# A change to a kernel

A Trainium2 kernel in raw Bass. Each change is traced through the code before it is run; then its result is given, and at the end why.

## The inputs

The reference program's inputs, by name, type and shape:

~~~text
L0_attn_x: float32 [2, 512, 512]
L0_attn_Wq: float32 [512, 512]
L0_attn_Wk: float32 [512, 128]
L0_attn_Wv: float32 [512, 128]
L0_attn_Wo: float32 [512, 512]
L0_ffn_w1q: float32 [1376, 128]
L0_ffn_a1: float32 [2, 512]
L0_ffn_b1: float32 [1376, 2]
L0_ffn_w3q: float32 [1376, 128]
L0_ffn_a3: float32 [2, 512]
L0_ffn_b3: float32 [1376, 2]
L0_ffn_w2q: float32 [512, 344]
L0_ffn_a2: float32 [2, 1376]
L0_ffn_b2: float32 [512, 2]
L1_attn_wq: float32 [512, 4096]
L1_attn_wk: float32 [512, 1024]
L1_attn_wv: float32 [512, 1024]
L1_attn_wo: float32 [4096, 512]
L1_ffn_w_gate_up: float32 [2752, 512]
L1_ffn_w_down: float32 [512, 1376]
~~~

## The kernel

This version passes the check below. Parts that the changes do not touch are left out, as marked.

~~~python
from contextlib import ExitStack
import concourse.bass as bass
from concourse import mybir
F32 = mybir.dt.float32
F32R = mybir.dt.float32r
BF16 = mybir.dt.bfloat16
ALU = mybir.AluOpType
ACT = mybir.ActivationFunctionType
AX_X = mybir.AxisListType.X
P = 128
B, T, D = 2, 512, 512
KT = D // P
NT = B * T // P
QT = T // P
NG, HPG = 8, 4
# ... lines 16 to 25 left out
class LayerNorm:
    RING = 3
    INVERSES = 5
    def __init__(self, nc, m, ctx, name, banks, folded=False, fresh=False, stats=False, first=0, count=NT, ring=RING,
                 row=None, turns=None, wrap=NT, to=None, parted=None):
        sb = lambda n, shape: ctx.enter_context(nc.sbuf_tensor(f"{name}_{n}", shape, F32))
        sem = lambda n: m.once(nc.alloc_semaphore(f"{name}_{n}"))
        self.nc, self.m, self.folded, self.fresh = nc, m, folded, fresh
        self.first, self.count, self.ring, self.wrap = first, count, ring, wrap
        self.parted = parted or [range(first, first + count)]
# ... lines 36 to 57 left out
    def scales(self, dve):
        self.variances(dve)
        self.inverses(dve)
    def variances(self, dve, part=0):
        nc, m = self.nc, self.m
        tiles = self.parted[part]
        if self.stats:
            for t in tiles:
                if self.fresh:
                    dve.wait_ge(m.x_loaded[t], 16)
                last = nc.vector.bn_stats(m.stats[:, t, :], m.x[:, t, :])
            self.link(dve, last)
        for t in tiles:
            last = nc.vector.bn_aggr(self.mv[:, t, :], m.stats[:, t, :])
        self.link(dve, last)
        self.link(dve, nc.vector.tensor_scalar(self.mine(self.ve, part), self.mine(self.mv[:, :, 1], part), EPS, None, ALU.add))
        assert self.steps == self.moments + part * (self.moments + self.INVERSES)
    def inverses(self, dve, part=0):
        nc = self.nc
        ve, sd, y0, y1, y2, rstd = (self.mine(x, part) for x in (self.ve, self.sd, self.y0, self.y1, self.y2, self.rstd))
        dve.wait_ge(self.root, part + 1)
        self.link(dve, nc.vector.reciprocal(y0, sd))
        self.link(dve, nc.vector.tensor_tensor(y1, y0, y0, ALU.mult))
        self.link(dve, nc.vector.tensor_tensor(y2, y1, ve, ALU.mult))
        self.link(dve, nc.vector.tensor_scalar(y1, y2, -0.5, 1.5, ALU.mult, ALU.add))
        self.link(dve, nc.vector.tensor_tensor(rstd, y0, y1, ALU.mult))
    def all_tiles(self):
        return range(self.first, self.first + self.count)
# ... lines 86 to 88 left out
    def parts(self, dve):
        self.scales(dve)
        self.rows(dve, 0)
        self.rows(dve, 1)
        for t in range(self.count):
            if t + 2 < self.count:
                self.rows(dve, t + 2)
            self.low(dve, t)
    def rows(self, dve, t):
        nc, m = self.nc, self.m
        n = self.ring
        if t >= n:
            dve.wait_ge(self.turned, t - n + 1)
        x = self.first + t
        made = nc.vector.tensor_scalar(self.row[:, t % self.ring, :], m.x[:, x, :], self.mv[:, x, 0:1],
                                       self.rstd[:, x:x + 1], ALU.subtract, ALU.mult)
        if self.folded:
            made.then_inc(self.row_made, 1)
            dve.wait_ge(self.row_made, t + 1)
            made = nc.vector.tensor_reduce(self.quarter[:, t % self.ring, :],
                                           self.row[:, t % self.ring, :].rearrange("p (k n) -> p n k", k=KT), AX_X, ALU.add)
        made.then_inc(self.row_ready, 1)
    def low(self, dve, t):
        nc, m = self.nc, self.m
        dve.wait_ge(self.hi_done, t + 1)
        nc.vector.tensor_tensor(self.h_lo[:, :, self.tokens(t)],
                                self.bank[t % len(self.bank)][:, :].rearrange("p (k n) -> p k n", k=KT),
                                self.h_hi[:, :, self.tokens(t)].bitcast(F32), ALU.subtract).then_inc(self.lo_done, 1)
        if self.folded:
            dve.wait_ge(self.f_hi_done, t + 1)
            nc.vector.tensor_tensor(m.f_lo[:, self.tokens(t)], self.fbank[t % self.ring][:, 0:P],
                                    m.f_hi[:, self.tokens(t)].bitcast(F32), ALU.subtract).then_inc(self.lo_done, 1)
# ... lines 121 to 123 left out
    def high(self, act, t):
        nc, m = self.nc, self.m
        act.wait_ge(self.turned, t + 1)
        nc.scalar.activation(self.h_hi[:, :, self.tokens(t)],
                             self.bank[t % len(self.bank)][:, :].rearrange("p (k n) -> p k n", k=KT), ACT.Copy).then_inc(self.hi_done, 1)
        if self.folded:
            nc.scalar.activation(m.f_hi[:, self.tokens(t)], self.fbank[t % self.ring][:, 0:P],
                                 ACT.Copy).then_inc(self.f_hi_done, 1)
    def turn(self, pe, t):
        nc, m = self.nc, self.m
        if t == 0:
            pe.wait_ge(m.fetched, m.fetched_all)
        pe.wait_ge(self.row_ready, t + 1)
        n = self.ring
        if t >= n:
            self.wait(pe, t - n + 1)
        for k in range(KT):
            last = nc.tensor.transpose(self.bank[t % len(self.bank)][:, k * P:(k + 1) * P],
                                       self.row[:, t % self.ring, k * P:(k + 1) * P], m.ident[:, :])
        if self.folded:
            last = nc.tensor.transpose(self.fbank[t % self.ring][:, 0:P], self.quarter[:, t % self.ring, :], m.ident[:, :])
        last.then_inc(self.turned, 1)
# ... lines 146 to 149 left out
AHEAD = 4
# ... lines 151 to 176 left out
def attention1(nc, m, inp, fresh, ahead):
# ... lines 178 to 181 left out
    NC = 6
    V = NC - 1
# ... lines 184 to 187 left out
    LAST = 2 * NG - 1
    with ExitStack() as ctx:
        sb = lambda n, shape, dt=F32: ctx.enter_context(nc.sbuf_tensor(f"a1_{n}", shape, dt))
        ps = lambda n: ctx.enter_context(nc.psum_tensor(f"a1_{n}", [P, 512], F32))
        sem = lambda n: ctx.enter_context(nc.semaphore(f"a1_{n}"))
        next_w = [x.rearrange("p (r n) -> p r n", r=NRAW) for x in m.w_split]
        w_hi, w_lo = (x.rearrange("p (c k n) -> p c k n", c=NC, k=KT) for x in m.w_split)
        wo_hi, wo_lo = sb("wo_hi", [P, HPG, D], F32R), sb("wo_lo", [P, HPG, D], F32R)
        p_hi, p_lo = sb("p_hi", [P, B, NC, T], F32R), sb("p_lo", [P, B, NC, T], F32R)
# ... lines 197 to 206 left out
        done = 0 if fresh else QT
        ln = LayerNorm(nc, m, ctx, "n2", score, fresh=fresh, stats=True, first=done, count=NT - done, row=prob[1])
        next_ln = LayerNorm(nc, m, ctx, "n3a", None, count=QT, ring=2, row=rot_a, turns=[xo[(XO_FIRST + XO_ALL * LAST + k) % 2] for k in LN_LAST])
        tables, stats_made = sem("tables"), sem("stats_made")
# ... lines 211 to 218 left out
        split = 0 if fresh else AHEAD
# ... lines 220 to 227 left out
        def turn_v_bank(u):
            return xo[xo_at(u - 1, TURN_V) % 2] if u else xo[NC % 2]
# ... lines 230 to 237 left out
        def _(sp):
            def load(g, k):
                n = 10 * g + k - NRAW_A
                if n >= 0:
                    if n % 10 < NC:
                        sp.wait_ge(w_ready, NC * (n // 10) + n % 10 + 1)
                    else:
                        sp.wait_ge(wo_ready, HPG * (n // 10) + n % 10 - NC + 1)
                load_attention_piece(sp, m, inp, g, k)
            for g in range(NG):
                for k in range(NC + HPG):
                    if g or k >= NRAW_A or fresh:
                        load(g, k)
                    if g == 0 and k == NRAW_A - 1:
                        sp.dma_start(m.rope1[:, :, :], m.rope1_in).then_inc(tables, 16)
            if ahead:
                sp.wait_ge(w_ready, NC * NG)
# ... lines 255 to 259 left out
        def _(pe):
# ... lines 261 to 264 left out
            def project(u, c):
                g, b = u // 2, u % 2
                bank = x_bank(u, c)
                pe.wait_ge(w_ready, NC * g + c + 1)
# ... lines 269 to 278 left out
                else:
                    pe.wait_ge(added, QT * (u - 1) + c - 3)
                tok = slice(b * T, (b + 1) * T)
                for k in range(KT):
                    last = three(bank[:, :], w_hi[:, c, k, :], w_lo[:, c, k, :], m.h_hi[:, k, tok], m.h_lo[:, k, tok],
                                 k == 0, k == KT - 1)
                last.then_inc(x_made, 1)
            def turn_v(u):
                pe.wait_ge(v_read, u + 1)
                pe.wait_ge(rotated, 5 * (u + 1))
                bank = turn_v_bank(u)
                for t in range(QT):
                    last = nc.tensor.transpose(bank[:, t * P:(t + 1) * P], raw_v[:, t * P:(t + 1) * P], m.ident[:, :])
                last.then_inc(v_turned, 1)
            def scores(u, i, bank):
                b, n, per, e = u % 2, (i + 1) * P, HPG // S_BANKS[i], S_ALL * u + S_CUM[i] + bank
                if i == 0:
                    pe.wait_ge(p_ready, 5 * (u + 1))
                if e >= NS:
                    pe.wait_ge(exped, heads_done(e - NS))
                out, q = score[e % NS], slice(i * P, (i + 1) * P)
                for h in range(per):
                    c = 1 + bank * per + h
                    last = three(out[:, h * n:(h + 1) * n], p_hi[:, b, c, q], p_lo[:, b, c, q], p_hi[:, b, 0, 0:n],
                                 p_lo[:, b, 0, 0:n], h == 0, h == per - 1)
                last.then_inc(scored, 1)
            def turn(u, i, j):
                n = J_ALL * u + J_CUM[i] + j
                if j == 0:
                    pe.wait_ge(normed, 2 * (QT * u + i + 1))
                if n >= 2:
                    pe.wait_ge(ring_read, n - 1)
                for h in range(HPG):
                    last = nc.tensor.transpose(ring[n % 2][:, h * P:(h + 1) * P],
                                               prob[i % 2][:, h, j * P:(j + 1) * P], m.ident[:, :])
                last.then_inc(turned, 1)
            def weigh(u, i, j):
                n, b = J_ALL * u + J_CUM[i] + j, u % 2
                pe.wait_ge(ring_read, n + 1)
                if j == 0:
                    if i == 0:
                        pe.wait_ge(v_ready, u + 1)
                    if QT * u + i >= 1:
                        pe.wait_ge(c_ready, QT * u + i)
                v = slice(j * P, (j + 1) * P)
                last = three(cbank[:, :], p_hi[:, b, V, v], p_lo[:, b, V, v], pt_hi[:, n % NPT, :], pt_lo[:, n % NPT, :],
                             j == 0, j == i)
                last.then_inc(pt_used, 1)
            def out_project(u, i):
                g = u // 2
                pe.wait_ge(c_ready, QT * u + i + 1)
                if i < 2:
                    if u < LAST:
                        pe.wait_ge(rotated, 5 * (u + 1) + i + 3)
                    elif i == 1:
                        pe.wait_ge(added, QT * u + 1)
                elif i == 2:
                    pe.wait_ge(rotated, 5 * (u + 2)) if u < LAST else pe.wait_ge(added, QT * u + 2)
                elif u < LAST:
                    pe.wait_ge(added, QT * u + 3)
                else:
                    next_ln.wait(pe, 3)
                bank = out_bank(u, i)
                for h in range(HPG):
                    if u % 2 == 0 and i == 0:
                        pe.wait_ge(wo_ready, HPG * g + h + 1)
                    last = three(bank[:, :], c_hi[:, i % 2, h * P:(h + 1) * P], c_lo[:, i % 2, h * P:(h + 1) * P],
                                 wo_hi[:, h, :], wo_lo[:, h, :], h == 0, h == HPG - 1)
# ... lines 347 to 360 stand in the diff
                if now:
                    turn(u, 1, 1)
                    scores(u, 3, 1)
                    weigh(u, 0, 0)
# ... lines 365 to 380 stand in the diff
                    scores(u, 3, 3)
                    if tail:
                        pe.wait_ge(added, QT * u)
                        next_ln.turn(pe, 0)
                    weigh(u, 2, 0)
                    weigh(u, 2, 1)
                    out_project(u, 1)
                    if tail:
                        next_ln.wait(pe, 1)
# ... lines 390 to 395 stand in the diff
                if more:
                    project(u + 1, V)
                if now:
                    turn(u, 3, 1)
                    turn(u, 3, 2)
                    out_project(u, 2)
                    turn(u, 3, 3)
                    if tail:
                        next_ln.wait(pe, 2)
                        next_ln.turn(pe, 2)
                        pe.wait_ge(added, QT * u + 3)
                        next_ln.turn(pe, 3)
                if u < 0:
                    ln.wait(pe, ln.count)
                if more:
                    scores(u + 1, 0, 0)
                    scores(u + 1, 1, 0)
                    scores(u + 1, 1, 1)
                if now:
                    weigh(u, 3, 0)
                    weigh(u, 3, 1)
                    weigh(u, 3, 2)
                    weigh(u, 3, 3)
                if more:
                    scores(u + 1, 2, 0)
                    turn_v(u + 1)
                    turn(u + 1, 0, 0)
                    scores(u + 1, 2, 1)
                    scores(u + 1, 2, 2)
                if now:
                    out_project(u, 3)
                if more:
                    turn(u + 1, 1, 0)
                    scores(u + 1, 2, 3)
                if then:
                    project(u + 2, 0)
                if more:
                    scores(u + 1, 3, 0)
        @block.vector
        def _(dve):
            def maxima(u, i, bank):
                per, n, e = HPG // S_BANKS[i], (i + 1) * P, S_ALL * u + S_CUM[i] + bank
                dve.wait_ge(scored, e + 1)
                if bank == 0 and QT * u + i >= 2:
                    dve.wait_ge(exped, 16 * u + 4 * i - 4)
                for h in range(per):
                    at = bank * per + h
                    last = masked_maximum(nc, m, score[e % NS][:, h * n:(h + 1) * n], n, nmax[:, i % 2, at:at + 1])
                last.then_inc(maxed, 1)
            def normalise(u, i, pair):
                dve.wait_ge(exped, 16 * u + 4 * i + 2 * (pair + 1))
                heads = slice(2 * pair, 2 * pair + 2)
                nc.vector.reciprocal(rinv[:, i % 2, heads], rsum[:, i % 2, heads]).then_inc(inverted, 1)
                dve.wait_ge(inverted, 2 * (QT * u + i) + pair + 1)
                for h in (2 * pair, 2 * pair + 1):
                    pr = prob[i % 2][:, h, 0:(i + 1) * P]
                    last = nc.vector.tensor_scalar(pr, pr, rinv[:, i % 2, h:h + 1], None, ALU.mult)
                last.then_inc(normed, 1)
            def low(u, i, j):
                n = J_ALL * u + J_CUM[i] + j
                dve.wait_ge(pt_hi_done, n + 1)
                nc.vector.tensor_tensor(pt_lo[:, n % NPT, :], ring[n % 2][:, :],
                                        pt_hi[:, n % NPT, :].bitcast(F32), ALU.subtract).then_inc(ring_read, 1)
            def head_low(u, i):
                dve.wait_ge(c_hi_done, QT * u + i + 1)
                nc.vector.tensor_tensor(c_lo[:, i % 2, :], cbank[:, :], c_hi[:, i % 2, :].bitcast(F32),
                                        ALU.subtract).then_inc(c_ready, 1)
            def rotate(u, c):
                dve.wait_ge(x_made, NC * u + c + 1)
                n = 5 * u + c
                if n >= 2:
                    dve.wait_ge(p_ready, n - 1)
                r, q = x_bank(u, c), 2 * (c > 0)
                nc.vector.tensor_tensor(rot_a[:, c % 2, :], r[:, :], m.rope1[:, q, :], ALU.mult)
                nc.vector.tensor_tensor(rot_b[0:64, c % 2, :], r[64:128, :], m.rope1[64:128, q + 1, :], ALU.mult)
                nc.vector.tensor_tensor(rot_b[64:128, c % 2, :], r[0:64, :], m.rope1[0:64, q + 1, :],
                                        ALU.mult).then_inc(rotated, 1)
            def v_low(u):
                dve.wait_ge(v_hi_done, u + 1)
                nc.vector.tensor_tensor(p_lo[:, u % 2, V, :], turn_v_bank(u)[:, :], p_hi[:, u % 2, V, :].bitcast(F32),
                                        ALU.subtract).then_inc(v_ready, 1)
            def add_out(u, i):
                n = QT * u + i
                dve.wait_ge(outed, (QT + HPG - 1) * u + (i + 1 if i < QT - 1 else QT + HPG - 1))
                xt = m.x[:, (u % 2) * QT + i, :]
                nc.vector.tensor_tensor(xt, out_bank(u, i)[:, :], xt, ALU.add).then_inc(added, 1)
# ... lines 482 to 491 stand in the diff
                if now:
                    normalise(u, 3, 0)
                    normalise(u, 3, 1)
                    low(u, 2, 2)
                    if tail:
                        dve.wait_ge(stats_made, QT)
                        next_ln.scales(dve)
                        next_ln.rows(dve, 0)
                        next_ln.rows(dve, 1)
                    add_out(u, 1)
                    if tail:
                        next_ln.low(dve, 0)
# ... lines 504 to 509 stand in the diff
                    low(u, 3, 1)
                    low(u, 3, 2)
                    if tail:
                        next_ln.low(dve, 1)
                        next_ln.rows(dve, 3)
                    add_out(u, 2)
                    low(u, 3, 3)
                    if tail:
                        next_ln.low(dve, 2)
                        next_ln.low(dve, 3)
                if more:
                    maxima(u + 1, 0, 0)
                    maxima(u + 1, 1, 0)
                    maxima(u + 1, 1, 1)
                    normalise(u + 1, 0, 0)
                    normalise(u + 1, 0, 1)
                    normalise(u + 1, 1, 0)
                if now:
                    head_low(u, 3)
                if more:
                    maxima(u + 1, 2, 0)
                    normalise(u + 1, 1, 1)
                    low(u + 1, 0, 0)
                    v_low(u + 1)
                    maxima(u + 1, 2, 1)
                if now:
                    add_out(u, 3)
                if more:
                    maxima(u + 1, 2, 2)
                    maxima(u + 1, 2, 3)
                    normalise(u + 1, 2, 0)
                    normalise(u + 1, 2, 1)
                    low(u + 1, 1, 0)
                if then:
                    rotate(u + 2, 0)
                if more:
                    head_low(u + 1, 0)
                    low(u + 1, 1, 1)
                if then:
                    rotate(u + 2, 1)
                if more:
                    low(u + 1, 2, 0)
                    maxima(u + 1, 3, 0)
                    maxima(u + 1, 3, 1)
                if then:
                    rotate(u + 2, 2)
                if more:
                    head_low(u + 1, 1)
                    maxima(u + 1, 3, 2)
                    low(u + 1, 2, 1)
                if then:
                    rotate(u + 2, 3)
                if more:
                    add_out(u + 1, 0)
                    maxima(u + 1, 3, 3)
        @block.scalar
        def _(act):
            def exponentials(u, i, heads):
                per = HPG // S_BANKS[i]
                for h in heads:
                    e = S_ALL * u + S_CUM[i] + h // per
                    act.wait_ge(maxed, e + 1)
                    if h == 0 and QT * u + i >= 2:
                        s = QT * u + i - 2
                        act.wait_ge(turned, J_ALL * (s // QT) + J_CUM[s % QT] + s % QT + 1)
                    if h == 0 and u == 0 and i == 1:
                        act.wait_ge(ln.turned, ln.count)
                    n = (i + 1) * P
                    nc.scalar.activation(prob[i % 2][:, h, 0:n], score[e % NS][:, (h % per) * n:(h % per + 1) * n], ACT.Exp,
                                         bias=nmax[:, i % 2, h:h + 1], scale=-1.0, accum_out=rsum[:, i % 2, h:h + 1],
                                         ).then_inc(exped, 1)
            def high(u, i, j):
                n = J_ALL * u + J_CUM[i] + j
                act.wait_ge(turned, n + 1)
                if n >= NPT:
                    act.wait_ge(pt_used, n - NPT + 1)
                nc.scalar.activation(pt_hi[:, n % NPT, :], ring[n % 2][:, :], ACT.Copy).then_inc(pt_hi_done, 1)
            def head_high(u, i):
                act.wait_ge(pt_used, J_ALL * u + J_CUM[i] + i + 1)
                if QT * u + i >= 2:
                    s = QT * u + i - 2
                    act.wait_ge(outed, (QT + HPG - 1) * (s // QT) + (s % QT + 1 if s % QT < QT - 1 else QT + HPG - 1))
                nc.scalar.activation(c_hi[:, i % 2, :], cbank[:, :], ACT.Copy).then_inc(c_hi_done, 1)
            def read_v(u):
                act.wait_ge(x_made, NC * (u + 1))
                if u >= 1:
                    act.wait_ge(v_turned, u)
                nc.scalar.activation(raw_v[:, :], x_bank(u, V)[:, :], ACT.Copy).then_inc(v_read, 1)
            def part_high(u, c):
                act.wait_ge(summed, 5 * u + c + 1)
                nc.scalar.activation(p_hi[:, u % 2, c, :], rot_a[:, c % 2, :], ACT.Copy).then_inc(p_hi_done, 1)
            def v_high(u):
                act.wait_ge(v_turned, u + 1)
                nc.scalar.activation(p_hi[:, u % 2, V, :], turn_v_bank(u)[:, :], ACT.Copy).then_inc(v_hi_done, 1)
            def weights_high(g, c):
                slot, landed, count = piece(g, c)
                act.wait_ge(landed, count)
                if g >= 1:
                    act.wait_ge(x_made, NC * (2 * g - 1) + c + 1)
                nc.scalar.activation(w_hi[:, c, :, :], m.raw[:, slot, :].rearrange("p (k n) -> p k n", k=KT),
                                     ACT.Copy).then_inc(w_hi_done, 1)
            def next_weights_high(p):
                act.wait_ge(m.loaded[p], 16 * (m.loads_before[p] + 1))
                act.wait_ge(x_made, NC * 2 * NG)
                nc.scalar.activation(feed_forward_piece(next_w[0], 0, p), feed_forward_piece(m.raw, 0, p),
                                     ACT.Copy).then_inc(m.f1_w_hi_done, 1)
            def out_weights_high(g, h):
                slot, landed, count = piece(g, NC + h)
                act.wait_ge(landed, count)
                if g >= 1:
                    act.wait_ge(outed, (QT + HPG - 1) * (2 * g - 1) + QT + h)
                nc.scalar.activation(wo_hi[:, h, :], m.raw[:, slot, :], ACT.Copy).then_inc(wo_hi_done, 1)
            if not done:
# ... lines 623 to 635 stand in the diff
                late, early = u % 2 and 1 <= u < LAST, u % 2 == 0 and u + 2 < 2 * NG
                tail = ahead and not more
                if now:
                    exponentials(u, 2, [0])
                if fresh_out:
                    out_weights_high(g, 0)
                if late:
                    weights_high(g + 1, 3)
                if tail:
                    next_weights_high(0)
                if now:
                    high(u, 1, 0)
                    exponentials(u, 2, [1, 2, 3])
                if late:
                    weights_high(g + 1, 4)
                if tail:
                    next_weights_high(1)
                if fresh_out:
                    out_weights_high(g, 1)
                    out_weights_high(g, 2)
                if now:
                    head_high(u, 0)
                if fresh_out:
                    out_weights_high(g, 3)
                if now:
                    high(u, 1, 1)
                if late:
                    weights_high(g + 1, 5)
                if tail:
                    next_weights_high(2)
                if more:
                    part_high(u + 1, 0)
                if now:
# ... lines 669 to 680 stand in the diff
                    weights_high(g + 1, 0)
                if now:
                    high(u, 2, 2)
                    exponentials(u, 3, [3])
                if early:
# ... lines 686 to 691 stand in the diff
                        next_ln.high(act, 0)
                    high(u, 3, 0)
                    head_high(u, 2)
                if more:
                    part_high(u + 1, 4)
                if now:
                    high(u, 3, 1)
                    high(u, 3, 2)
                if tail:
                    next_ln.high(act, 1)
                if more:
                    read_v(u + 1)
                if now:
                    high(u, 3, 3)
                if tail:
                    next_ln.high(act, 2)
                    next_ln.high(act, 3)
                if more:
                    exponentials(u + 1, 0, range(HPG))
                    exponentials(u + 1, 1, [0, 1, 2])
                if now:
                    head_high(u, 3)
                if more:
                    exponentials(u + 1, 1, [3])
                    v_high(u + 1)
                if early:
                    weights_high(g + 1, 2)
                if more:
                    high(u + 1, 0, 0)
        @block.gpsimd
        def _(pool):
            def part_sum(u, c):
                pool.wait_ge(rotated, 5 * u + c + 1)
                nc.gpsimd.tensor_tensor(rot_a[:, c % 2, :], rot_a[:, c % 2, :], rot_b[:, c % 2, :],
                                        ALU.add).then_inc(summed, 1)
            def part_low(u, c):
                pool.wait_ge(p_hi_done, 5 * u + c + 1)
                nc.gpsimd.tensor_tensor(p_lo[:, u % 2, c, :], rot_a[:, c % 2, :], p_hi[:, u % 2, c, :].bitcast(F32),
                                        ALU.subtract).then_inc(p_ready, 1)
            def weights_low(g, c):
                pool.wait_ge(w_hi_done, NC * g + c + 1)
                nc.gpsimd.tensor_tensor(w_lo[:, c, :, :], m.raw[:, piece(g, c)[0], :].rearrange("p (k n) -> p k n", k=KT),
                                        w_hi[:, c, :, :].bitcast(F32), ALU.subtract).then_inc(w_ready, 1)
            def out_weights_low(g, h):
                pool.wait_ge(wo_hi_done, HPG * g + h + 1)
                nc.gpsimd.tensor_tensor(wo_lo[:, h, :], m.raw[:, piece(g, NC + h)[0], :],
                                        wo_hi[:, h, :].bitcast(F32), ALU.subtract).then_inc(wo_ready, 1)
            for c in range(split, NC):
                weights_low(0, c)
            for u in range(-1, 2 * NG):
                g, more = u // 2, u + 1 < 2 * NG
                late, early = u % 2 and 1 <= u < LAST, u % 2 == 0 and u + 2 < 2 * NG
                if more:
                    part_sum(u + 1, 0)
                    part_low(u + 1, 0)
                    part_sum(u + 1, 1)
                if late:
                    weights_low(g + 1, 5)
                if ahead and not more:
                    for p in range(3):
                        pool.wait_ge(m.f1_w_hi_done, p + 1)
                        nc.gpsimd.tensor_tensor(feed_forward_piece(next_w[1], 0, p), feed_forward_piece(m.raw, 0, p),
                                                feed_forward_piece(next_w[0], 0, p).bitcast(F32),
                                                ALU.subtract).then_inc(m.f1_w_ready, 1)
                if u % 2 == 0:
                    out_weights_low(g, 2)
                    out_weights_low(g, 3)
                if more:
# ... lines 760 to 765 left out
                if early:
# ... lines 767 to 772 left out
                if early:
# ... lines 774 to 796 left out
def project0(nc, m, inp, fresh):
# ... lines 798 to 804 left out
    with ExitStack() as ctx:
        sb = lambda n, shape, dt=F32: ctx.enter_context(nc.sbuf_tensor(f"p0_{n}", shape, dt))
        ps = lambda n: ctx.enter_context(nc.psum_tensor(f"p0_{n}", [P, 512], F32))
        sem = lambda n: m.once(nc.alloc_semaphore(f"p0_{n}"))
# ... lines 809 to 816 left out
        ln = LayerNorm(nc, m, ctx, "n0", [ps(f"turned{k}") for k in range(LayerNorm.RING)], fresh=fresh, wrap=H0_TILES, to=(m.h0_hi, m.h0_lo),
                       parted=PARTS, row=ln_rows.rearrange("p (r d) -> p r d", d=D))
        loaded, tables = [sem(f"loaded{k}") for k in range(KT)], sem("tables")
# ... lines 820 to 824 left out
        def _(sp):
            def load_x(first, count):
                sp.dma_start(m.x[:, first:first + count, :], m.x_in[:, first:first + count, :]).then_inc(m.x_loaded[first], 16)
# ... lines 828 to 838 left out
            for to, of in ((m.cos0, "c_cos0"), (m.sin0, "c_sin0"), (m.nsin0, "c_nsin0")):
                sp.dma_start(to[:, :, :], inp[of]).then_inc(tables, 16)
# ... lines 841 to 845 left out
        def _(pe):
# ... lines 847 to 854 left out
            ln.turn(pe, 0)
            ln.turn(pe, 1)
# ... lines 857 to 868 left out
            ln.turn(pe, 2)
# ... lines 870 to 873 left out
            ln.turn(pe, 3)
# ... lines 875 to 878 left out
            for t in range(2, NT):
# ... lines 880 to 889 left out
                if t + 2 < NT:
                    ln.turn(pe, t + 2)
        @block.scalar
        def _(act):
            def high(t):
                r = rot_a[t % 2]
                act.wait_ge(summed, 2 * t + 1)
                nc.scalar.activation(m.q2[t][:, :, 0:4:2, :], twice(r[:, 0:QW]), ACT.Copy,
                                     scale=float(HD0) ** -0.5).then_inc(hi_done, 1)
                act.wait_ge(summed, 2 * t + 2)
                nc.scalar.activation(m.k2[t][:, :, 0:2, :], twice(r[:, QW:QW + KW]), ACT.Copy).then_inc(hi_done, 1)
            def weights_high(k):
                act.wait_ge(loaded[k], 16)
                nc.scalar.activation(w_hi[:, k, :], raw_w[k], ACT.Copy).then_inc(w_hi_done, 1)
# ... lines 904 to 907 left out
            weights_high(0)
            ln.high(act, 0)
            weights_high(1)
            ln.high(act, 1)
            weights_high(2)
            weights_high(3)
# ... lines 914 to 931 left out
        def _(dve):
            def low(t):
                dve.wait_ge(hi_done, 2 * t + 1)
                query_low(nc, m, t, rot_a[t % 2]).then_inc(q_ready, 1)
# ... lines 936 to 940 left out
            ln.variances(dve, 0)
            fill(0)
            fill(1)
            ln.inverses(dve, 0)
            ln.rows(dve, 0)
            ln.rows(dve, 1)
# ... lines 947 to 950 left out
            ln.low(dve, 0)
            ln.low(dve, 1)
            ln.variances(dve, 1)
            ln.inverses(dve, 1)
            ln.rows(dve, 2)
            ln.rows(dve, 3)
            fill(6)
            fill(7)
            ln.variances(dve, 2)
            ln.low(dve, 2)
            ln.inverses(dve, 2)
            ln.variances(dve, 3)
            ln.inverses(dve, 3)
            ln.rows(dve, 4)
            dve.wait_ge(tables, 16 * 3)
            for t in range(NT):
# ... lines 967 to 971 left out
                if t >= 2:
                    low(t - 1)
                if t >= 1 and t + 4 < NT:
                    ln.rows(dve, t + 4)
# ... lines 976 to 981 left out
                if t == 0:
                    ln.low(dve, 3)
                if t == 1:
                    low(0)
                if 2 <= t < NT - 2:
                    ln.low(dve, t + 2)
# ... lines 988 to 1019 left out
def attend0(nc, m, inp):
# ... lines 1021 to 1036 left out
    done = m.hand_over()
    with ExitStack() as ctx:
        sb = lambda n, shape, dt=F32: ctx.enter_context(nc.sbuf_tensor(f"a0_{n}", shape, dt))
        ps = lambda n: ctx.enter_context(nc.psum_tensor(f"a0_{n}", [P, 512], F32))
        sem = lambda n: m.once(nc.alloc_semaphore(f"a0_{n}"))
# ... lines 1042 to 1056 left out
        next_ln = LayerNorm(nc, m, ctx, "n1a", None, count=QT, ring=1, turns=[None])
# ... lines 1058 to 1070 left out
        nc.clear_and_free_semaphores(done)
# ... lines 1072 to 1083 left out
        def _(pe):
            count = {"score": 0}
# ... lines 1086 to 1092 left out
            def claim_score():
                count["score"] += 1
                if count["score"] > NS:
                    pe.wait_ge(score_read, count["score"] - NS)
                return score[(count["score"] - 1) % NS]
# ... lines 1098 to 1124 left out
            def scores(u, i, x, bank):
# ... lines 1126 to 1137 left out
                scored_by[QT * u + i] = count["score"]
# ... lines 1139 to 1202 left out
            def turn_rows(t):
# ... lines 1204 to 1208 left out
                turned_at[t] = (out, count["score"])
# ... lines 1210 to 1316 left out
        def _(dve):
            count = {"score": 0}
            def next_score():
                count["score"] += 1
                dve.wait_ge(scored, count["score"])
                return score[(count["score"] - 1) % NS]
# ... lines 1323 to 1378 left out
            def low(t):
                dve.wait_ge(c_hi_done, t + 1)
                nc.vector.tensor_tensor(c_lo[:, t % 2, :, :], qkbank[:, :].rearrange("p (k n) -> p k n", k=KT),
                                        c_hi[:, t % 2, :, :].bitcast(F32), ALU.subtract).then_inc(c_ready, 1)
            def add_tile(t):
                nc.vector.tensor_tensor(m.x[:, t, :], next_score()[:, :], m.x[:, t, :], ALU.add).then_inc(score_read, 1)
                dve.wait_ge(score_read, count["score"])
# ... lines 1386 to 1404 left out
            for u in range(-1, NU + 1):
# ... lines 1406 to 1410 left out
                if u == NU - 1:
                    dve.wait_ge(stats_made, QT)
                    next_ln.variances(dve)
                maxima(u, 2, 0, 0)
                maxima(u, 2, 0, 1)
                if first is not None:
                    low(first)
                maxima(u, 2, 0, 2)
                maxima(u, 2, 0, 3)
                if tail:
                    low(QT)
                take_heads(u - 1, 2)
                if tail:
# ... lines 1424 to 1426 left out
                    low(QT + 1)
                    add_tile(QT + 1)
                    low_row(3)
                    low(QT + 2)
# ... lines 1431 to 1437 left out
                if u == NU - 1:
                    next_ln.inverses(dve)
# ... lines 1440 to 1442 left out
                if first is not None:
                    low(first + 1)
# ... lines 1445 to 1455 left out
                if tail:
                    add_tile(QT + 2)
                    low(QT + 3)
# ... lines 1459 to 1498 left out
            def high(u, i, x, j):
                if not live(u):
                    return
                mm = weight_at(u, i, x, j)
                act.wait_ge(exped, mm + 1)
                if mm >= NP:
                    act.wait_ge(weighed, mm - NP + 1)
                nc.scalar.activation(p_hi[:, mm % NP, :], prob[:, mm % NE, :], ACT.Copy).then_inc(p_hi_done, 1)
# ... lines 1507 to 1656 left out
def feed_forward0(nc, m, inp, ahead):
# ... lines 1658 to 1664 left out
    done = m.hand_over()
    with ExitStack() as ctx:
        sb = lambda n, shape, dt=F32: ctx.enter_context(nc.sbuf_tensor(f"f0_{n}", shape, dt))
        ps = lambda n: ctx.enter_context(nc.psum_tensor(f"f0_{n}", [P, 512], F32))
        sem = lambda n: m.once(nc.alloc_semaphore(f"f0_{n}"))
# ... lines 1670 to 1682 left out
        ln = LayerNorm(nc, m, ctx, "n1", out, first=QT, count=QT, ring=2)
        next_ln = LayerNorm(nc, m, ctx, "n2a", [gbank[1]], count=QT, ring=1, row=ln.row)
# ... lines 1685 to 1698 left out
        nc.clear_and_free_semaphores(done)
# ... lines 1700 to 1717 left out
        def _(act):
            def weights_high(n):
                act.wait_ge(w_loaded[n], 16)
                nc.scalar.activation(gate_up_part(w_hi, n), gate_up_raw(m, n), ACT.Copy).then_inc(m.w_hi_done, 1)
# ... lines 1722 to 1747 left out
            for b in range(B):
                for n in range(NM):
# ... lines 1750 to 1755 left out
                    if b == 0 and n == 2:
                        weights_high(2)
                        weights_high(3)
                    if b == 0 and n == 3:
                        weights_high(4)
                        weights_high(5)
# ... lines 1762 to 1838 left out
        def _(dve):
# ... lines 1840 to 1882 left out
            ln.variances(dve)
# ... lines 1884 to 1886 left out
            for b in range(B):
                for n in range(NM):
# ... lines 1889 to 1891 left out
                    if b == 0 and 1 <= n <= QT:
                        ln.low(dve, n - 1)
                    if b == 0 and n == 0:
                        ln.inverses(dve)
                    if b == 0 and n < QT:
                        ln.rows(dve, n)
# ... lines 1898 to 1905 left out
                    if ahead and b and n == FIRST - 2:
                        dve.wait_ge(stats_made, QT)
                        next_ln.variances(dve)
                    if ahead and b and n == FIRST - 1:
                        next_ln.inverses(dve)
                    if ahead and b and 0 <= n - FIRST < QT:
                        next_ln.low(dve, n - FIRST)
                    if ahead and b and 0 <= n + 1 - FIRST < QT:
                        next_ln.rows(dve, n + 1 - FIRST)
# ... lines 1915 to 1926 left out
        def _(pe):
# ... lines 1928 to 2010 left out
            for b in range(B):
                for n in range(NM):
# ... lines 2013 to 2029 left out
                    if b == 0 and 1 <= n <= QT:
                        ln.turn(pe, n - 1)
# ... lines 2032 to 2037 left out
                    if ahead and b and 0 <= n - FIRST < QT:
                        next_ln.turn(pe, n - FIRST)
# ... lines 2040 to 2043 left out
def feed_forward1(nc, m, inp, fresh, x_out):
# ... lines 2045 to 2047 left out
    with ExitStack() as ctx:
        sb = lambda n, shape, dt=F32: ctx.enter_context(nc.sbuf_tensor(f"f1_{n}", shape, dt))
        ps = lambda n: ctx.enter_context(nc.psum_tensor(f"f1_{n}", [P, 512], F32))
        sem = lambda n: ctx.enter_context(nc.semaphore(f"f1_{n}"))
# ... lines 2052 to 2057 left out
        done = 0 if fresh else QT
        ln = LayerNorm(nc, m, ctx, "n3", out, fresh=fresh, stats=True, first=done, count=NT - done)
# ... lines 2060 to 2085 left out
        def _(pe):
# ... lines 2087 to 2116 left out
            early = 0 if done else QT + 2
            for t in range(early):
                ln.turn(pe, t)
            if not done:
                ln.wait(pe, QT)
            for s in range(ALL):
                up(s, 0)
                if s == 0:
                    for t in range(early, ln.count):
                        ln.turn(pe, t)
                up(s, 1)
                if s == 1:
                    ln.wait(pe, ln.count)
# ... lines 2130 to 2133 left out
        def _(act):
            def weights_high(s, p):
                n = 3 * s + p
                act.wait_ge(m.loaded[n % NRAW], 16 * (m.loads_before[n % NRAW] + n // NRAW + 1))
                if s >= 2:
                    if p < 2:
                        act.wait_ge((gated, upped)[p], s - 1)
                    else:
                        wait_down(act, s - 2)
                nc.scalar.activation(piece(w_hi, s, p), piece(raw, s, p), ACT.Copy).then_inc(w_hi_done, 1)
            if not done:
                ln.roots(act)
            if done:
                ln.roots(act)
            if fresh:
                for p in range(3):
                    weights_high(0, p)
            for t in range(ln.count):
                ln.high(act, t)
            for s in range(ALL):
                w = tiles[s % NM][1]
                if s + 1 < ALL:
                    weights_high(s + 1, 0)
                    weights_high(s + 1, 1)
# ... lines 2158 to 2161 left out
                if s + 1 < ALL:
                    weights_high(s + 1, 2)
# ... lines 2164 to 2168 left out
        def _(dve):
# ... lines 2170 to 2174 left out
            ln.parts(dve)
# ... lines 2176 to 2196 left out
def program(nc, inp, out, phases=("attn0", "ffn0", "attn1", "ffn1")):
    with ExitStack() as ctx:
        sb = lambda n, shape, dt=F32: ctx.enter_context(nc.sbuf_tensor(n, shape, dt))
        sem = lambda n: ctx.enter_context(nc.semaphore(n))
# ... lines 2201 to 2236 left out
        if "attn0" in phases:
            scope, ssb, fresh = stage("attn0")
            with scope:
                m.q2 = [rows.rearrange("p (h s n) -> p h s n", s=4, n=HD0) for rows in query_rows]
                m.k2 = [rows.rearrange("p (g s n) -> p g s n", s=4, n=HD0) for rows in key_rows]
# ... lines 2242 to 2244 left out
                rows = (NG * HPG + NG) * HD0
                m.rot_b = [late[:, k * rows:(k + 1) * rows] for k in range(2)]
                m.late_a, m.late_b = late[:, 2 * rows:3 * rows], m.rot_b[(NT - 1) % 2]
# ... lines 2248 to 2251 left out
                tables, width = m.mask_w[:, P:T - P], QT * HD0 // 2
                m.cos0, m.sin0, m.nsin0 = (tables[:, k * width:(k + 1) * width].rearrange("p (t n) -> p t n", t=QT)
# ... lines 2254 to 2280 left out
class Memory:
# ... lines 2282 to 2286 left out
    def hand_over(self):
        done, self.counted = self.counted, []
        return done
def laid_out(inputs):
# ... lines 2291 to 2296 left out
    def filled(x, parts, width):
        x = np.ascontiguousarray(x).reshape(parts, -1, x.shape[-1])
        gap = np.zeros((parts, width - x.shape[1], x.shape[2]), x.dtype)
        return np.concatenate([x, gap], axis=1).reshape(parts * width, x.shape[2])
# ... lines 2301 to 2360 left out
~~~

## The check

Each version is built for the chip and then run in the instruction-level simulator with its race detector on. The run must end, and the outputs must be finite and agree with the reference within bounds. A version can fail by a data race, a semaphore race, a deadlock, NaN or inf, wrong values, a read of memory that it has not written, or a refusal by the build. The simulator fills memory that was never written with NaN and refuses most reads of bytes that still belong to an earlier tile.

## Change 1, to the kernel above

~~~diff
--- before.py
+++ after.py
@@ -347,14 +347,11 @@
                     if i == QT - 1 and h < HPG - 1:
                         last.then_inc(outed, 1)
                 last.then_inc(outed, 1)
-            early = 0 if done else QT + 2
-            for t in range(early):
-                ln.turn(pe, t)
             if not done:
+                for t in range(ln.count):
+                    ln.turn(pe, t)
                 ln.wait(pe, QT)
             project(0, 0)
-            for t in range(early, ln.count):
-                ln.turn(pe, t)
             for u in range(-1, 2 * NG):
                 now, more, then = u >= 0, u + 1 < 2 * NG, u + 2 < 2 * NG
                 tail = ahead and not more
@@ -365,16 +362,22 @@
                     scores(u, 3, 2)
                 if more:
                     project(u + 1, 1)
+                if u < 0 and done:
+                    ln.turn(pe, 0)
                 if now:
                     turn(u, 2, 0)
                     weigh(u, 1, 0)
                 if more:
                     project(u + 1, 2)
+                if u < 0 and done:
+                    ln.turn(pe, 1)
                 if now:
                     turn(u, 2, 1)
                     weigh(u, 1, 1)
                 if more:
                     project(u + 1, 3)
+                if u < 0 and done:
+                    ln.turn(pe, 2)
                 if now:
                     turn(u, 2, 2)
                     out_project(u, 0)
@@ -390,6 +393,8 @@
                         next_ln.turn(pe, 1)
                 if more:
                     project(u + 1, 4)
+                if u < 0 and done:
+                    ln.turn(pe, 3)
                 if now:
                     turn(u, 3, 0)
                     weigh(u, 2, 2)
@@ -482,10 +487,25 @@
                 if u == 2 * NG - 2:
                     dve.wait_ge(added, n + 1)
                     nc.vector.bn_stats(m.stats[:, (u % 2) * QT + i, :], xt).then_inc(stats_made, 1)
-            ln.parts(dve)
-            dve.wait_ge(tables, 16)
-            for c in range(V - 1):
-                rotate(0, c)
+            if not done:
+                ln.parts(dve)
+                dve.wait_ge(tables, 16)
+                for c in range(V - 1):
+                    rotate(0, c)
+            else:
+                ln.variances(dve)
+                dve.wait_ge(tables, 16)
+                rotate(0, 0)
+                ln.inverses(dve)
+                rotate(0, 1)
+                ln.rows(dve, 0)
+                ln.rows(dve, 1)
+                rotate(0, 2)
+                ln.rows(dve, 2)
+                ln.low(dve, 0)
+                rotate(0, 3)
+                ln.rows(dve, 3)
+                ln.low(dve, 1)
             for u in range(-1, 2 * NG):
                 now, more, then = u >= 0, u + 1 < 2 * NG, u + 2 < 2 * NG
                 tail = ahead and not more
@@ -504,6 +524,9 @@
                         next_ln.rows(dve, 2)
                 if more:
                     rotate(u + 1, 4)
+                if u < 0 and done:
+                    ln.low(dve, 2)
+                    ln.low(dve, 3)
                 if now:
                     low(u, 3, 0)
                     head_low(u, 2)
@@ -623,13 +646,11 @@
                 ln.roots(act)
             if done:
                 ln.roots(act)
-            for t in range(ln.count):
-                ln.high(act, t)
-                if t == 0:
-                    for c in range(split, NC - 1):
-                        weights_high(0, c)
-                if t == 2:
-                    weights_high(0, NC - 1)
+            if not done:
+                for t in range(ln.count):
+                    ln.high(act, t)
+            for c in range(split, NC):
+                weights_high(0, c)
             for u in range(-1, 2 * NG):
                 now, more = u >= 0, u + 1 < 2 * NG
                 g, fresh_out = u // 2, now and u % 2 == 0
@@ -669,12 +690,16 @@
                     high(u, 2, 0)
                 if more:
                     part_high(u + 1, 1)
+                if u < 0 and done:
+                    ln.high(act, 0)
                 if now:
                     high(u, 2, 1)
                     head_high(u, 1)
                     exponentials(u, 3, [0])
                 if more:
                     part_high(u + 1, 2)
+                if u < 0 and done:
+                    ln.high(act, 1)
                 if now:
                     exponentials(u, 3, [1, 2])
                 if early:
@@ -686,6 +711,9 @@
                     weights_high(g + 1, 1)
                 if more:
                     part_high(u + 1, 3)
+                if u < 0 and done:
+                    ln.high(act, 2)
+                    ln.high(act, 3)
                 if now:
                     if tail:
                         next_ln.roots(act)
~~~

### Trace

1. The hunks, in order.
 - PE prologue: the `early` split goes. If `not done`, all `ln.turn` calls and `ln.wait(pe, QT)` come before `project(0, 0)`. If `done`, nothing precedes `project(0, 0)`.
 - PE loop at u=-1, `done` only: `ln.turn` 0, 1, 2, 3 follow `project(0,1)`, `(0,2)`, `(0,3)`, `(0,4)`. They touch the `score` banks, the `row` ring (`prob[1]`), `row_ready` and `turned`.
 - DVE prologue: `ln.parts` and four `rotate` calls stay when `not done`. Otherwise variances, inverses, rows and lows are interleaved with rotates.
 - DVE loop: after `rotate(u + 1, 4)`, `ln.low` 2 and 3.
 - ACT prologue: the highs stay only if `not done`; then `weights_high(0, c)` for c in `range(split, NC)`.
 - ACT loop at u=-1: high 0 after `part_high(0,1)`, high 1 after `part_high(0,2)`, highs 2 and 3 after `part_high(0,3)`.

2. Counts. With `done = QT = 4`: `first=4, count=4`, ring 3, so four of each of turn, rows, high and low are needed. PE has 0,1,2,3. DVE rows are 0,1,2,3 and lows 0,1 then 2,3. ACT highs are 0,1,2,3. With `done = 0` the count is 8; PE, ACT and `parts` each loop over `ln.count`. `weights_high` in the `done` case covers pieces 4 and 5 in ascending order, as `weights_low` waits `NC * g + c + 1`. No count is short.

3. Does the fresh case deadlock with all eight turns ahead of `project(0, 0)`? `parts` issues rows 0, 1, then rows t+2 and low t. Turn 3 needs `row_ready` 4 and goes through `self.wait(pe, 1)`. Rows 3 needs `turned` 1; low 0 needs `hi_done` 1; high 0 needs `turned` 1. A middle trip: turn 5 needs `row_ready` 6 and the wait for 3; rows 5 needs `turned` 3 and follows low 2, which needs high 2 and turn 2. Last: turn 7 needs the wait for 5, hence low 4, high 4 and turn 4. Nothing here needs weights or a projection. The body of `wait` is left out; its other use, guarding bank reuse, indicates a count of `lo_done`.

4. ACT in the fresh case runs `weights_high(0, 0..5)` only after high 7. Could SP's wait on `w_ready` hold up something LN needs? The old order also put high 0 ahead of every `weights_high`, and high 0 already needed the statistics of all eight tiles (`dve.wait_ge(m.x_loaded[t], 16)`) and `m.fetched`. So those loads do not depend on weights. The rope `tables` transfer is issued after piece `NRAW_A - 1`, before the first piece with a `w_ready` wait. The new order adds no cycle here.

5. The `done` case, first trips.
 - DVE: `variances`, `tables`, then `rotate(0,0)` needs `x_made` 1. PE starts with `project(0,0)`; `w_ready` for the first `AHEAD` pieces comes from before. The bank waits in lines 269 to 278 are partly left out; the two `xo` banks indicate a wait on earlier rotates.
 - `inverses` waits `root` 1. ACT runs `roots` first, fed by `variances`. It closes.
 - `rotate(0,1)` needs `x_made` 2: `project(0,1)` is ahead of turn 0 on PE. Rows 0 and 1 have t < 3 and do not wait.
 - Turn 0 needs `row_ready` 1, then `project(0,2)`, then turn 1 with `row_ready` 2. Neither needs DVE to pass `rotate(0,2)`.

6. Middle trips.
 - `rotate(0,2)`: `x_made` 3 and, with n=2, `p_ready` 1. Pool, after `weights_low(0,4)` and `(0,5)`, runs `part_sum(0,0)` and `part_low(0,0)`. That needs `part_high(0,0)`, which is on ACT before any high. Pieces 4 and 5 are split before it on ACT, and for g=0 `weights_high` waits only for the landing.
 - Rows 2 gives `row_ready` 3. Low 0 needs high 0, which follows `part_high(0,1)`; that needs `summed` 2, hence `rotated` 2. Both are past, and turn 0 is past.
 - `rotate(0,3)`: `x_made` 4 from `project(0,3)`, ahead of turn 2 on PE; `p_ready` 2 from `part_low(0,1)`, whose part high precedes high 0. Pool lines 760 to 765 are left out, but the unchanged order can ask only for rotates already made by then, up to c=2.
 - Rows 3 needs `turned` 1. Low 1 needs high 1, after `part_high(0,2)` (`rotated` 3) and turn 1. Both hold.

7. Last trips.
 - PE: turn 2 (`row_ready` 3), `project(0,4)`, then turn 3 with `row_ready` 4 and `self.wait(pe, 1)`, met by low 0.
 - DVE: `rotate(0,4)` needs `x_made` 5 and `p_ready` 3; `part_high(0,2)` precedes high 1, so this is supplied.
 - ACT: `part_high(0,3)` needs `rotated` 4, given before rows 3. High 2 needs turn 2; high 3 needs turn 3. `part_high(0,4)` comes after high 3 and is not needed by `rotate(0,4)`.
 - DVE lows 2 and 3 need highs 2 and 3, and neither waits for anything after them. PE goes on to `project(0,5)` and `ln.wait(pe, 4)`, met after low 3. The chain has no cycle.

8. Does a projection read `h` while LN writes it? `project(0, c)` reads tokens 0 to 511; `ln` writes tiles 4 to 7, tokens 512 to 1023. The first reader of that half is `project(u + 2, 0)` at u=-1, which follows `ln.wait(pe, ln.count)` on PE. In the fresh case `ln.wait(pe, QT)` covers batch 0 first. No overlap.

9. PSUM. The transposes write `score`, projections write `xo`. The PSUM page of the Trainium skill ties both `has_written` clearing and collisions to a bank, so interleaving a transpose with a projection in another bank is harmless. Turn 3's reuse waits for low 0, and low 0 itself waited for high 0, so both readers of the old bank are finished. `scores(0,0,0)` comes after `ln.wait(pe, ln.count)`.

10. SBUF rows. Rows 3 overwrites slot 0 after `turned` 1, whose increment sits on the last transpose. `prob[1]` is next written by `exponentials(0, 1, ...)`, which keeps `act.wait_ge(ln.turned, ln.count)`; highs 2 and 3 precede it on ACT. `prob[0]` is not a row buffer.

11. DVE hazards. The Trainium skill's VectorE page warns that queue order alone does not make a same-engine read after write safe. The statistics chain still goes through `self.link` after each dependent step; the body of `link` is left out, and no link is removed. A rotate between `variances` and `inverses` uses `rot_a`, `rot_b`, `xo` and rope, none of them statistics. `rot_a` reuse is held by `p_ready`. The `steps` assertion sees the same step count, because `rotate` does not call `link`.

12. Semaphores: `ln`'s `hi_done`, `lo_done`, `row_ready` and `turned` each keep one incrementing engine and, in the `done` case, targets that never fall. No operand form or allocation is new.

13. No fault stands. The riskiest new access is turn 3 into a `score` bank amid the projections, closed by `self.wait(pe, t - n + 1)` and low 0 placed before `rotate(0,3)`. The cross-engine order closes by steps 5 to 7. The remaining doubt lies in the left-out bank waits and Pool lines. The forecast is a pass.

Verdict before the run: it passes the check (chance of passing: 88 in 100).

### Result

The version passed the check. It also gave the right result on a Trainium2 chip.

## Why change 1 passed

A near version deadlocked:

~~~text
DeadlockException: Deadlock detected!
simulate(): machine quiescent with 43 timeline(s) still parked — deadlock:
  core 0 I-11939: parked on SemWait { wait: SyncWait { sync_type: semaphore, id: 208, ant_name: Some("a1_p_ready"), wait_mode: sem_ge_imm, wait_value: Some(1), wait_reg: None }, receive_overhead_ns: 7 }
  core 0 I-14128: parked on SemWait { wait: SyncWait { sync_type: semaphore, id: 207, ant_name: Some("a1_summed"), wait_mode: sem_ge_imm, wait_value: Some(1), wait_reg: None }, receive_overhead_ns: 8 }
[cut]
~~~

From that version to this one:

~~~diff
--- before.py
+++ after.py
@@ -650,5 +650,5 @@
                 for t in range(ln.count):
                     ln.high(act, t)
-            for c in range(split, NC - 1):
+            for c in range(split, NC):
                 weights_high(0, c)
             for u in range(-1, 2 * NG):
@@ -689,6 +689,4 @@
                 if now:
                     high(u, 2, 0)
-                if u < 0:
-                    weights_high(0, NC - 1)
                 if more:
                     part_high(u + 1, 1)
~~~

The fragile place is the start of the Activation and Pool queues. Pool runs `for c in range(split, NC): weights_low(0, c)` before its loop, so its first `part_sum(0, 0)` stands behind `weights_low(0, 5)`, which waits `w_hi_done` 6. This version has Activation run `for c in range(split, NC)`, up to `weights_high(0, 5)`, before any `part_high`. That gives the sixth increment without needing any `part_sum` from Pool.

The near version stopped at `range(split, NC - 1)` and ran `weights_high(0, NC - 1)` at u=-1, just before `part_high(u + 1, 1)` and so behind `part_high(0, 0)`. Activation then waits `a1_summed` 1 (I-14128), which only `part_sum(0, 0)` gives. Pool is likely parked on `w_hi_done` 6; the printed part of the message does not show it. Vector reaches `rotate(0, 2)`, whose `p_ready` wait is n - 1 = 1, and parks there (I-11939).

The deciding rule is from the code: each queue takes its waits in order, and these orders close a cycle. The rest of the moved LayerNorm work keeps supplier before consumer: each turn follows the projection that the blocking rotate needs, and highs 0 and 1 follow only part highs whose rotates are already issued.

The trace in hindsight. The forecast was right. Step 6 decided it: pieces 4 and 5 are split on Activation before `part_high(0,0)`, and Pool takes `weights_low(0,4)` and `(0,5)` before `part_sum(0,0)`. Recounted: `rotate(0,2)` needs `p_ready` 1, `rotate(0,3)` 2, `rotate(0,4)` 3; rows 3 needs `turned` 1.

Steps 3, 5, 6 and 9 leaned on left-out lines: the body of `wait`, the bank waits of `project`, the Pool order and the number of `score` banks. The pass settles the simulator's deadlock doubt about them, for the configurations run. The chip's right result is a separate run.

To carry over. When work moves from an engine's prologue into its loop, check whether another engine's prologue waits for it before giving the signal that the new place stands behind; here the last `weights_high` must precede the first `part_high`.
